# A change to a kernel

A Trainium2 kernel in raw Bass. Each change is traced through the code before it is run; then its result is given, and at the end why.

## The inputs

From the reference program:

~~~python
kernel_name = 'mk_cond_resid_d2_seqx_r2_6278c0'
_drawn_inputs = setup_inputs
def setup_inputs(seed: int=0):
    np.random.seed(seed)
    _w = jnp.asarray
    def _rec_inputs():
        import jax
        import jax.numpy as jnp
        _rk = jax.random.key(seed)
        x = -7.109e-05 + 0.9999 * jax.random.normal(jax.random.fold_in(_rk, 1), (32, 128, 2048), jnp.float32)
        _lenS = 128 - jax.random.randint(jax.random.fold_in(_rk, 7), (32,), 0, max(1, 128 // 4) + 1, jnp.int32)
        _lenS2 = 128 - jax.random.randint(jax.random.fold_in(_rk, 8), (32,), 0, max(1, 128 // 4) + 1, jnp.int32)
        itok_B_0_15 = jax.random.randint(jax.random.fold_in(_rk, 11), (32,), 0, 16, jnp.int32)
        itok_B_3_7 = jax.random.randint(jax.random.fold_in(_rk, 12), (32,), 3, 8, jnp.int32)
        return (x, itok_B_0_15, itok_B_3_7)
    x, itok_B_0_15, itok_B_3_7 = _rec_inputs()
    def _L0_cond_setup():
        import jax, jax.numpy as jnp
        import numpy as np
        B, C, T = (64, 128, 2048)
        S, D = (16, 128)
        key = jax.random.key(seed)
        k1, k2, k3 = jax.random.split(key, 3)
        x = jax.random.normal(k1, (B, C, T), dtype=jnp.float32)
        condition = jax.random.randint(k2, (B,), 0, S, dtype=jnp.int64)
        bound = float(np.sqrt(6.0 / C))
        weights = jax.random.uniform(k3, (S, C, D), dtype=jnp.float32, minval=-bound, maxval=bound)
        return {'x': x, 'condition': condition, 'weights': weights}
    _L0_cond_all = _L0_cond_setup()
    _L0_cond_in = {k: v for k, v in _L0_cond_all.items() if k in ('weights',)}
    del _L0_cond_all
    def _L1_cond_setup():
        import jax, jax.numpy as jnp
        import numpy as np
        MAX_LORAS, OUT, IN = (8, 2048, 2048)
        B, S = (4, 1024)
        key = jax.random.key(seed)
        k1, k2, k3 = jax.random.split(key, 3)
        x = jax.random.normal(k1, (B, S, IN), dtype=jnp.float32)
        weight = jax.random.normal(k2, (MAX_LORAS, OUT, IN), dtype=jnp.float32) * 0.02
        adapter_ids = jax.random.randint(k3, (B,), 0, MAX_LORAS, dtype=jnp.int32)
        return {'x': x, 'weight': weight, 'adapter_ids': adapter_ids}
    _L1_cond_all = _L1_cond_setup()
    _L1_cond_in = {k: v for k, v in _L1_cond_all.items() if k in ('weight',)}
    del _L1_cond_all
    return {'x': x, 'itok_B_0_15': itok_B_0_15, 'itok_B_3_7': itok_B_3_7, 'L0_cond_weights': _L0_cond_in['weights'], 'L1_cond_weight': _L1_cond_in['weight']}
def setup_inputs(seed=0):
    import zlib
    import numpy as np
    out = dict(_drawn_inputs(seed))
    spreads = {}
    factors = {}
    for name, (base, spread) in spreads.items():
        noise = np.random.default_rng([zlib.crc32(name.encode()), seed]).standard_normal(out[name].shape)
        drawn = base * np.exp(spread * noise) if base else spread * noise
        out[name] = jnp.asarray(drawn.astype(out[name].dtype))
    for name, factor in factors.items():
        out[name] = (out[name] * factor).astype(out[name].dtype)
    return out
~~~

## The kernel

This version passes the check below. Parts that the changes do not touch are left out, as marked.

~~~python
from contextlib import ExitStack
import concourse.bass as bass
from concourse import mybir
F32 = mybir.dt.float32
F32R = mybir.dt.float32r
I32 = mybir.dt.int32
ALU = mybir.AluOpType
COPY = mybir.ActivationFunctionType.Copy
AX_X = mybir.AxisListType.X
ds = bass.ds
P = 128
B = 32
T = 2048
NC = 512
CHUNKS = T // NC
STEPS = CHUNKS * B
KB = T // P
SQ = 32
QUAD = P // SQ
PIECES = 4
KP = KB // PIECES
PF = SQ * KP
XF = T // QUAD
OA = NC // SQ
WBUF = KB * NC
HALF = KP * NC // 2
RAMP = 4
AHEAD = 2
FORTH, BACK = (0, 2, 1, 3), (2, 0, 3, 1)
XQ = T // PIECES
EXPERTS = 8
MAXQ = 32
DMA = 16
def build(nc, x, cond, adapter, w0, w1, out):
    ctx = ExitStack()
    with ctx:
        def sb(name, shape, dt=F32):
            return ctx.enter_context(nc.sbuf_tensor(name, shape, dt))
        def ps(name, shape):
            return ctx.enter_context(nc.psum_tensor(name, shape, F32))
        def sem(name):
            return ctx.enter_context(nc.semaphore(name))
        w_high = sb("w_high", [P, 2 * WBUF], F32R)
        w_low = sb("w_low", [P, 2 * WBUF], F32R)
        w_nat = [sb(f"w_nat{s}", [P, OA * PF]) for s in range(2)]
        w_turn = [sb(f"w_turn{s}", [P, KP * NC]) for s in range(2)]
        x_nat = sb("x_nat", [P, QUAD * XF])
        x_turn = sb("x_turn", [P, KB * P])
        x_high = [sb(f"x_high{s}", [P, KB * P], F32R) for s in range(2)]
        x_low = [sb(f"x_low{s}", [P, KB * P], F32R) for s in range(2)]
        z_raw = sb("z_raw", [P, NC])
        z_high = sb("z_high", [P, NC], F32R)
        z_low = sb("z_low", [P, NC], F32R)
        a_full = [sb(f"a_full{s}", [P, P]) for s in range(2)]
        a_high = sb("a_high", [P, P], F32R)
        a_low = sb("a_low", [P, P], F32R)
        out_sb = [sb(f"out_sb{s}", [P, NC]) for s in range(2)]
        ident = sb("ident", [P, P])
        chunk_seq, counting, key_row, not_before, own, before, before_group = (
            w_turn[1][:, i * P:(i + 1) * P] for i in range(7))
        by_group, at_step = a_full[0][:, 0:2 * MAXQ], a_full[1][:]
        small = w_turn[1][:, 13 * P:15 * P]
        score, scores = small[:, 0:1], w_turn[1][:, 9 * P:9 * P + B]
        has = w_turn[1][:, 10 * P:10 * P + B + 1]
        from_last, other, place, in_first, order = (small[:, 32 + i * B:32 + (i + 1) * B] for i in range(5))
        lead = small[0:1, 32 + 5 * B:32 + 5 * B + 8]
        part_i = sb("part_i", [P, 1], I32)
        seq_i = sb("seq_i", [P, 1], I32)
        mine_i = sb("mine_i", [P, 1], I32)
        quad_i = sb("quad_i", [P, 1], I32)
        ids_first = sb("ids_first", [B, B], I32)
        ids_row = sb("ids_row", [P, B], I32)
        cond_i = sb("cond_i", [P, 1], I32)
        expert_i = sb("expert_i", [P, 1], I32)
        best_i = sb("best_i", [P, 1], I32)
        first_e = sb("first_e", [P, 1], I32)
        cols = sb("cols", [P, 16])
        COLS = ["seq", "cond", "result", "group", "first_row", "first_eye", "one",
                "quad", "key", "group_key", "rank", "start", "first", "row", "next_group", "expert"]
        def col(first, last=None):
            return cols[:, COLS.index(first):COLS.index(last or first) + 1]
        SEQ, COND, RESULT, GROUP = range(4)
        step_tab = sb("step_tab", [4, STEPS + 2], I32)
        buffer_tab = sb("buffer_tab", [4, STEPS + 2], I32)
        ROW, EYE, FIRST = range(3)
        group_tab = sb("group_tab", [3, 2 * MAXQ + 2], I32)
        first_row_tab = sb("first_row_tab", [1, 1], I32)
        first_seq_tab = sb("first_seq_tab", [1, 8], I32)
        z_ps = [ps(f"z_ps{s}", [P, NC]) for s in range(RAMP)]
        out_ps = ps("out_ps", [P, NC])
        tab_ps = ps("tab_ps", [P, NC])
        group_ps, group_tab_ps, step_ps = tab_ps[:, 0:1], tab_ps[0:3, P:P + 2 * MAXQ], tab_ps[0:4, 2 * P:2 * P + STEPS]
        ids_first_loaded = sem("ids_first_loaded")
        ids_loaded = sem("ids_loaded")
        own_loaded = sem("own_loaded")
        consts_made = sem("consts_made")
        sort_step = sem("sort_step")
        sort_mm = sem("sort_mm")
        first_known = sem("first_known")
        tables_made = sem("tables_made")
        w_loaded = [sem(f"w_loaded{s}") for s in range(2)]
        w_first_loaded = sem("w_first_loaded")
        w_first_turned = sem("w_first_turned")
        w_first_rounded = sem("w_first_rounded")
        w_first_low = sem("w_first_low")
        w_diag = sem("w_diag")
        w_half_turned = sem("w_half_turned")
        w_turned = sem("w_turned")
        w_rounded = sem("w_rounded")
        w_half_low = sem("w_half_low")
        w_ready = sem("w_ready")
        xq_loaded = [sem(f"xq_loaded{s}") for s in range(RAMP)]
        xq_turned = sem("xq_turned")
        xq_high_made = sem("xq_high_made")
        xq_split = sem("xq_split")
        x_loaded = sem("x_loaded")
        x_turned = sem("x_turned")
        x_high_made = sem("x_high_made")
        x_split = sem("x_split")
        a_loaded = [sem(f"a_loaded{s}") for s in range(2)]
        a_ready = sem("a_ready")
        a_high_made = sem("a_high_made")
        a_split = sem("a_split")
        gemm_done = sem("gemm_done")
        z_copied = sem("z_copied")
        z_split = sem("z_split")
        out_made = sem("out_made")
        out_copied = sem("out_copied")
# ... lines 129 to 133 left out
        END = [slice(h * NC // 2, (h + 1) * NC // 2) for h in range(2)]
        end_ps = z_ps[2:]
        block = ctx.enter_context(nc.Block())
        def store_end(eng, h, at):
            eng.wait_ge(end_copied[h], 1)
            eng.dma_start(bass.AP(out.tensor, at, [[T, P], [1, NC // 2]]), out_sb[1][:, END[h]])\
                .then_inc(end_stored[h], DMA)
            eng.wait_ge(end_stored[h], DMA)
        def by_step(eng, row, t, most, tab=step_tab):
            return eng.value_load(tab[row:row + 1, ds(t, 1)], min_val=0, max_val=most)
        def of_group(eng, row, q, most, least=0):
            return eng.value_load(group_tab[row:row + 1, ds(q, 1)], min_val=least, max_val=most)
        def count_groups(eng):
            return by_step(eng, GROUP, STEPS - 1, MAXQ - 1) + 1
        def load_sequence(eng, b):
            for j in range(QUAD):
                eng.dma_start(x_nat[j * SQ:(j + 1) * SQ, :].rearrange("p (a f) -> p a f", a=QUAD),
                              x[ds(b, 1), :, j * XF:(j + 1) * XF].rearrange("o (a p) f -> p (o a) f", p=SQ))\
                    .then_inc(x_loaded, DMA)
        def load_a(eng, c, s):
            eng.dma_start(a_full[s][:], w0[ds(c, 1), :, :].rearrange("o c d -> (o c) d")).then_inc(a_loaded[s], DMA)
        def matrix_of(eng, t):
            return by_step(eng, COND, t, w0.shape[0] - 1)
        rows = w1.rearrange("e o i -> (e o) i")
        def first_values(engine, tab, most):
            _, values = nc.values_load_multi_w_load_instructions(
                tab, engines=[engine], min_val=0, max_val=most,
                skip_runtime_bounds_check_because="a number masked to eight experts, or a place within 32 sequences")
            return values
        def load_piece(eng, m, row, quads):
            chunk = rows[ds(row, NC), :].rearrange("(a p) i -> p a i", p=SQ)
            for j in quads:
                i0 = j * XF + m * PF
                eng.dma_start(w_nat[m % 2][j * SQ:(j + 1) * SQ, :].rearrange("p (a f) -> p a f", f=PF),
                              chunk[:, :, i0:i0 + PF]).then_inc(w_loaded[m % 2], DMA)
        def load_first_half(eng, row, h, quads, loaded):
            chunk = rows[ds(row, NC), :].rearrange("(a p) i -> p a i", p=SQ)
            some = slice(h * OA // 2, (h + 1) * OA // 2)
            for j in quads:
                eng.dma_start(w_nat[0][j * SQ:(j + 1) * SQ, :].rearrange("p (a f) -> p a f", f=PF)[:, some],
                              chunk[:, some, j * XF:j * XF + PF]).then_inc(loaded, DMA)
        def load_x_quarter(eng, m, s, b, quads):
            for j in quads:
                i0 = j * XF + m * PF
                eng.dma_start(x_nat[j * SQ:(j + 1) * SQ, s * XQ:(s + 1) * XQ].rearrange("p (a f) -> p a f", a=QUAD),
                              x[ds(b, 1), :, i0:i0 + PF].rearrange("o (a p) f -> p (o a) f", p=SQ))\
                    .then_inc(xq_loaded[s], DMA)
        @block.sync
        def _(sp):
            sp.dma_start(ids_first[:], adapter.partition_broadcast(B)).then_inc(ids_first_loaded, DMA)
            sp.dma_start(ids_row[:], adapter.partition_broadcast(P)).then_inc(ids_loaded, DMA)
            sp.dma_start(cond_i[:], bass.AP(cond.tensor, 0, [[0, CHUNKS], [1, B], [1, 1]])).then_inc(own_loaded, DMA)
            sp.dma_start(expert_i[:], bass.AP(adapter.tensor, 0, [[0, CHUNKS], [1, B], [1, 1]])).then_inc(own_loaded, DMA)
            sp.wait_ge(first_known, 1)
            row0 = first_values(mybir.EngineType.SP, first_row_tab[:], rows.shape[0] - NC)[0]
            load_first_half(sp, row0, 0, FORTH[:2], w_first_loaded)
            sp.wait_ge(first_known, 2)
            seqs = first_values(mybir.EngineType.SP, first_seq_tab[:, 0:RAMP], B - 1)
            load_x_quarter(sp, 0, 0, seqs[0], FORTH[:2])
            load_x_quarter(sp, 0, 1, seqs[1], FORTH[:2])
            load_first_half(sp, row0, 1, FORTH[:2], w_loaded[0])
            load_x_quarter(sp, 0, 2, seqs[2], FORTH)
            load_x_quarter(sp, 0, 3, seqs[3], FORTH)
            load_piece(sp, 1, row0, FORTH[:2])
            for m in range(1, PIECES):
                if m > 1:
                    sp.wait_ge(w_turned, m + 1)
                    load_piece(sp, m, row0, FORTH[:2])
                if m == PIECES - 1:
                    sp.wait_ge(tables_made, 2)
                    for s in range(2):
                        load_a(sp, matrix_of(sp, s), s)
                for s in (0, 2):
                    sp.wait_ge(xq_turned, (m - 1) * RAMP + s + 1)
                    load_x_quarter(sp, m, s, seqs[s], FORTH)
            row1 = of_group(sp, ROW, 1, rows.shape[0] - NC)
            b = by_step(sp, SEQ, RAMP, B - 1)
            for m in range(PIECES):
                sp.wait_ge(xq_turned, (PIECES - 1) * RAMP + m + 1)
                load_x_quarter(sp, m, m, b, FORTH)
            b = by_step(sp, SEQ, RAMP + 1, B - 1)
            for m in range(PIECES):
                if m == 1:
                    sp.wait_ge(x_turned, 2 * (RAMP + 1))
                    load_sequence(sp, b)
                sp.wait_ge(w_turned, PIECES + m + 1)
                load_piece(sp, m, row1, FORTH)
            with sp.Fori(2, count_groups(sp)) as q:
                row = of_group(sp, ROW, q, rows.shape[0] - NC)
                for m in range(PIECES):
                    sp.wait_ge(w_turned, q * PIECES + m + 1)
                    load_piece(sp, m, row, FORTH)
            store_end(sp, 1, by_step(sp, RESULT, STEPS - 1, B * P * T - NC) + NC // 2)
        @block.gpsimd
        def _(pool):
            pool.sem_inc(x_split, 2 * RAMP)
            nc.gpsimd.iota(part_i[:], [[0, 1]], channel_multiplier=1).then_inc(consts_made, 1)
            nc.gpsimd.memset(ident[:], 0.0).then_inc(consts_made, 1)
            nc.gpsimd.iota(from_last, [[-1, B]], base=B, channel_multiplier=0,
                           allow_small_or_imprecise_dtypes=True).then_inc(consts_made, 1)
            pool.wait_ge(consts_made, 2)
            nc.gpsimd.affine_select(out=ident[:], in_=ident[:], compare_op=ALU.not_equal, fill=1.0, base=0,
                                    pattern=[[-1, P]], channel_multiplier=1).then_inc(consts_made, 1)
            nc.gpsimd.iota(chunk_seq.rearrange("p (c b) -> p c b", b=B), [[512, CHUNKS], [1, B]], channel_multiplier=0,
                           allow_small_or_imprecise_dtypes=True).then_inc(consts_made, 1)
            nc.gpsimd.iota(counting, [[1, P]], channel_multiplier=0,
                           allow_small_or_imprecise_dtypes=True).then_inc(consts_made, 1)
            pool.wait_ge(consts_made, CONSTS)
            def x_rest(t, s):
                for h in range(2):
                    half = slice(h * T // 2, (h + 1) * T // 2)
                    pool.wait_ge(x_high_made, t * 2 + (h + 1))
                    nc.gpsimd.tensor_tensor(x_low[s][:, half], x_turn[:, half], x_high[s][:, half], ALU.subtract)\
                        .then_inc(x_split, 1)
            def z_rest(t):
                pool.wait_ge(z_copied, 2 * t + 2)
                nc.gpsimd.tensor_tensor(z_low[:], z_raw[:], z_high[:], ALU.subtract).then_inc(z_split, 1)
            def add_eye(s, loads):
                pool.wait_ge(a_loaded[s], loads * DMA)
                nc.gpsimd.tensor_tensor(a_full[s][:], a_full[s][:], ident[:], ALU.add).then_inc(a_ready, 1)
            def a_rest(t, s):
                pool.wait_ge(a_high_made, t + 1)
                nc.gpsimd.tensor_tensor(a_low[:], a_full[s][:], a_high[:], ALU.subtract).then_inc(a_split, 1)
            for m in range(PIECES):
                for s in range(RAMP):
                    part = slice(m * XQ, (m + 1) * XQ)
                    pool.wait_ge(xq_high_made, m * RAMP + s + 1)
                    nc.gpsimd.tensor_tensor(ramp_low[s][:, part], x_turn[:, s * XQ:(s + 1) * XQ], ramp_high[s][:, part],
                                            ALU.subtract).then_inc(xq_split, 1)
                    if (m, s) == (PIECES - 1, 1):
                        a_rest(0, 0)
                        add_eye(1, 1)
                if m == PIECES - 2:
                    add_eye(0, 1)
            z_rest(0)
            a_rest(1, 1)
            add_eye(0, 2)
            z_rest(1)
            a_rest(2, 0)
            z_rest(2)
            add_eye(1, 2)
            a_rest(3, 1)
            z_rest(3)
            add_eye(0, 3)
            a_rest(4, 0)
            with pool.Fori(RAMP // 2, STEPS // 2 - 1) as p:
                for s in (1, 0):
                    t = 2 * p + (2 - s)
                    z_rest(t - 1)
                    x_rest(t + 1, 1 - s)
                    add_eye(s, p + (2 - s))
                    a_rest(t, s)
            z_rest(STEPS - 2)
            add_eye(1, STEPS // 2)
        @block.scalar
        def _(act):
            act.sem_inc(out_copied, 1)
            act.sem_inc(x_loaded, (RAMP + 1) * QUAD * DMA)
            act.sem_inc(x_high_made, 2 * RAMP)
            def load_x(t):
                load_sequence(act, by_step(act, SEQ, t, B - 1))
            def place_of(t):
                return by_step(act, RESULT, t, B * P * T - NC)
            def take_x_half(t, s, h):
                half = slice(h * T // 2, (h + 1) * T // 2)
                act.wait_ge(x_turned, t * 2 + (h + 1))
                nc.scalar.activation(x_high[s][:, half], x_turn[:, half], COPY).then_inc(x_high_made, 1)
            def take_x(t, s):
                for h in range(2):
                    take_x_half(t, s, h)
            def take_z_raw(t, s):
                act.wait_ge(gemm_done, t + 2)
                nc.scalar.activation(z_raw[:], z_ps[s][:], COPY).then_inc(z_copied, 1)
            def take_z_high(s):
                nc.scalar.activation(z_high[:], z_ps[s][:], COPY).then_inc(z_copied, 1)
            def take_z(t, s):
                take_z_raw(t, s)
                take_z_high(s)
            def evict(t, s, stored):
                if stored is not None:
                    act.wait_ge(out_stored[s], stored * DMA)
                act.wait_ge(out_made, t + 1)
                nc.scalar.activation(out_sb[s][:], out_ps[:], COPY).then_inc(out_copied, 1)
            def store(t, s, at):
                act.wait_ge(out_copied, t + 2)
                act.dma_start(bass.AP(out.tensor, at, [[T, P], [1, NC]]), out_sb[s][:]).then_inc(out_stored[s], DMA)
            def take_a(t, s):
                act.wait_ge(a_ready, t + 1)
                nc.scalar.activation(a_high[:], a_full[s][:], COPY).then_inc(a_high_made, 1)
            def beside(t, s, stored, more=True):
                take_z(t - 1, 1 - s)
                if more:
                    take_x(t + 1, 1 - s)
                    load_x(t + 2)
                    act.wait_ge(a_split, t)
                    load_a(act, matrix_of(act, t + 1), 1 - s)
                at = place_of(t - 1)
                evict(t - 1, 1 - s, stored)
                store(t - 1, 1 - s, at)
                if more:
                    take_a(t, s)
# ... lines 335 to 344 left out
            def round_w(m, h):
                if h == 0:
                    act.wait_ge(w_half_turned, m)
                else:
                    act.wait_ge(w_turned, m + 3)
                at = m * KP * NC + h * HALF
                nc.scalar.activation(w_high[:, at:at + HALF], w_turn[m % 2][:, h * HALF:(h + 1) * HALF], COPY)\
                    .then_inc(w_rounded, 1)
            def round_x_quarter(m, s):
                act.wait_ge(xq_turned, m * RAMP + s + 1)
                nc.scalar.activation(ramp_high[s][:, m * XQ:(m + 1) * XQ], x_turn[:, s * XQ:(s + 1) * XQ], COPY)\
                    .then_inc(xq_high_made, 1)
            def round_first(h, i):
                part = slice(i * HALF, (i + 1) * HALF)
                columns = slice(h * NC // 2, (h + 1) * NC // 2)
                return nc.scalar.activation(w_high[:, part].rearrange("p (r o) -> p r o", o=NC)[:, :, columns],
                                            w_turn[0][:, part].rearrange("p (r o) -> p r o", o=NC)[:, :, columns], COPY)
# ... lines 362 to 443 left out
            for h in range(2):
                nc.scalar.activation(z_raw[:, END[h]], z_ps[1][:, END[h]], COPY).then_inc(z_copied, 1)
            at = place_of(STEPS - 1)
            act.wait_ge(out_stored[1], (STEPS // 2 - 1) * DMA)
            act.wait_ge(out_made, STEPS)
            nc.scalar.activation(out_sb[1][:, END[0]], end_ps[0][:, END[0]], COPY).then_inc(end_copied[0], 1)
            store_end(act, 0, at)
            act.wait_ge(out_stored[0], STEPS // 2 * DMA)
        @block.vector
        def _(dve):
            done = [0]
            def link(instruction):
                done[0] += 1
                instruction.then_inc(sort_step, 1)
                dve.wait_ge(sort_step, done[0])
            dve.sem_inc(w_turned, 2)
            dve.sem_inc(x_turned, 2 * RAMP)
            nc.vector.memset(cols[:], 0.0).then_inc(sort_step, 1)
            nc.vector.memset(step_tab[:], 0).then_inc(sort_step, 1)
            done[0] = 2
            dve.wait_ge(consts_made, 1)
            nc.vector.tensor_scalar(seq_i[:], part_i[:], B - 1, None, ALU.bitwise_and).then_inc(sort_step, 1)
            nc.vector.tensor_scalar(quad_i[:], part_i[:], P - B, None, ALU.bitwise_and).then_inc(sort_step, 1)
            nc.vector.tensor_scalar(mine_i[:], part_i[:], EXPERTS - 1, None, ALU.bitwise_and).then_inc(sort_step, 1)
            done[0] += 3
            dve.wait_ge(sort_step, done[0])
            nc.vector.tensor_copy(col("seq"), seq_i[:]).then_inc(sort_step, 1)
            nc.vector.tensor_copy(col("quad"), quad_i[:]).then_inc(sort_step, 1)
            nc.vector.tensor_scalar(col("result"), quad_i[:], float(NC // B), None, ALU.mult).then_inc(sort_step, 1)
            nc.vector.memset(col("one"), 1.0).then_inc(sort_step, 1)
            nc.vector.tensor_copy(has[:, B:B + 1], mine_i[:]).then_inc(sort_step, 1)
            done[0] += 5
            dve.wait_ge(sort_step, done[0])
            link(nc.vector.scalar_tensor_tensor(out=col("result"), in0=col("seq"), scalar=float(P * T),
                                                in1=col("result"), op0=ALU.mult, op1=ALU.add))
            assert done[0] == IDS_KNOWN
            def best_expert(n, ids):
                link(nc.vector.tensor_scalar(has[0:n, 0:B], ids[:], has[0:n, B:B + 1], float(EXPERTS),
                                             ALU.is_equal, ALU.mult))
                link(nc.vector.tensor_reduce(score[0:n], has[0:n], AX_X, ALU.add))
                link(nc.vector.transpose(scores[0:n], score[0:n].to_broadcast([n, B])))
                link(nc.vector.tensor_reduce(best_i[0:n, :], scores[0:n], AX_X, ALU.max))
            def take_best(n):
                link(nc.vector.tensor_scalar(first_e[0:n, :], best_i[0:n, :], EXPERTS - 1, None, ALU.bitwise_and))
            dve.wait_ge(ids_first_loaded, DMA)
            best_expert(B, ids_first)
            nc.vector.tensor_scalar(first_row_tab[:], best_i[0:1, :], EXPERTS - 1, T.bit_length() - 1, ALU.bitwise_and,
                                    ALU.logical_shift_left).then_inc(first_known, 1)
            take_best(B)
            link(nc.vector.tensor_tensor(in_first[0:1], ids_first[0:1, :], first_e[0:1, :].to_broadcast([1, B]),
                                         ALU.is_equal))
            dve.wait_ge(consts_made, CONSTS)
            link(nc.vector.tensor_tensor(order[0:1], in_first[0:1], from_last[0:1], ALU.mult))
            link(nc.vector.max(lead, order[0:1, :]))
            nc.vector.tensor_scalar(first_seq_tab[:], lead, -1.0, float(B), ALU.mult, ALU.add).then_inc(first_known, 1)
            dve.wait_ge(ids_loaded, DMA)
            dve.wait_ge(first_known, 2)
            best_expert(P, ids_row)
            take_best(P)
            link(nc.vector.tensor_tensor(other, ids_row[:], first_e[:].to_broadcast([P, B]), ALU.not_equal))
            link(nc.vector.scalar_tensor_tensor(out=place, in0=ids_row[:], scalar=1.0, in1=other,
                                                op0=ALU.add, op1=ALU.mult))
            link(nc.vector.scalar_tensor_tensor(
                out=key_row.rearrange("p (c b) -> p c b", b=B),
                in0=place.unsqueeze(1).to_broadcast([P, CHUNKS, B]), scalar=float(B),
                in1=chunk_seq.rearrange("p (c b) -> p c b", b=B), op0=ALU.mult, op1=ALU.add))
            link(nc.vector.tensor_tensor(own, key_row, ident[:], ALU.mult))
            link(nc.vector.reduce_sum(col("key"), own, AX_X))
            nc.vector.tensor_scalar(before, key_row, col("key"), None, ALU.is_lt).then_inc(sort_step, 1)
            nc.vector.tensor_tensor(col("group_key"), col("key"), col("seq"), ALU.subtract).then_inc(sort_step, 1)
            nc.vector.tensor_scalar(not_before, key_row, col("key"), None, ALU.is_ge).then_inc(sort_step, 1)
            done[0] += 3
            dve.wait_ge(sort_step, done[0])
            nc.vector.tensor_scalar(before_group, key_row, col("group_key"), None, ALU.is_lt).then_inc(sort_step, 1)
            nc.vector.reduce_sum(col("rank"), before, AX_X).then_inc(sort_step, 1)
            done[0] += 2
            dve.wait_ge(sort_step, done[0])
            link(nc.vector.reduce_sum(col("start"), before_group, AX_X))
            link(nc.vector.tensor_tensor(col("first"), col("rank"), col("start"), ALU.is_equal))
            assert done[0] == RANKED
            def add_identity(n, m, eye):
                squares = bass.AP(w_nat[m % 2], m * KP * PF, [[OA * PF, P], [PF + SQ, KP], [1, SQ]])
                one = ident[:, ds(eye, SQ)].unsqueeze(1).to_broadcast([P, KP, SQ])
                nc.vector.tensor_tensor(squares, squares, one, ALU.add).then_inc(w_diag, 1)
                dve.wait_ge(w_diag, n + 1)
            def turn(m, r0, r1):
                nat = w_nat[m % 2][:].rearrange("p (a r c) -> p r a c", r=KP, c=SQ)
                turned = w_turn[m % 2][:].rearrange("p (r a c) -> p r a c", r=KP, c=SQ)
                return nc.vector.transpose(turned[:, r0:r1], nat[:, r0:r1])
            def turn_fifth_x():
                for m in range(PIECES):
                    dve.wait_ge(xq_loaded[m], (PIECES + 1) * (QUAD * DMA))
                    dve.wait_ge(xq_split, (PIECES - 1) * RAMP + m + 1)
                    part = slice(m * XQ, (m + 1) * XQ)
                    turned = nc.vector.transpose(x_turn[:, part].rearrange("p (k a c) -> p k a c", a=QUAD, c=SQ),
                                                 x_nat[:, part].rearrange("p (a k c) -> p k a c", a=QUAD, c=SQ))
                    if m % 2 == 1:
                        turned.then_inc(x_turned, 1)
            def low_x(i):
                for h in range(2):
                    half = slice(h * T // 2, (h + 1) * T // 2)
                    dve.wait_ge(x_high_made, 2 * (RAMP + i) + h + 1)
                    nc.vector.tensor_tensor(x_low[i][:, half], x_turn[:, half], x_high[i][:, half], ALU.subtract)\
                        .then_inc(x_split, 1)
            def turn_x(t, ahead):
                dve.wait_ge(x_loaded, t * (QUAD * DMA) + (ahead + 1) * (QUAD * DMA))
                for h in range(2):
                    blocks = slice(h * KB // 2, (h + 1) * KB // 2)
                    dve.wait_ge(x_split, t * 2 + (2 * ahead - 1 + h))
                    nc.vector.transpose(x_turn[:].rearrange("p (k a c) -> p k a c", a=QUAD, c=SQ)[:, blocks],
                                        x_nat[:].rearrange("p (a k c) -> p k a c", a=QUAD, c=SQ)[:, blocks])\
                        .then_inc(x_turned, 1)
            def turn_x_quarter(m, s):
                dve.wait_ge(xq_loaded[s], (m + 1) * (QUAD * DMA))
                if m > 0:
                    dve.wait_ge(xq_split, (m - 1) * RAMP + s + 1)
                part = slice(s * XQ, (s + 1) * XQ)
                nc.vector.transpose(x_turn[:, part].rearrange("p (k a c) -> p k a c", a=QUAD, c=SQ),
                                    x_nat[:, part].rearrange("p (a k c) -> p k a c", a=QUAD, c=SQ)).then_inc(xq_turned, 1)
            def low_half(m, h):
                at = m * KP * NC + h * HALF
                dve.wait_ge(w_rounded, 2 * m + h + 1)
                return nc.vector.tensor_tensor(w_low[:, at:at + HALF], w_turn[m % 2][:, h * HALF:(h + 1) * HALF],
                                               w_high[:, at:at + HALF], ALU.subtract)
            def turn_first(h, i):
                some, part = slice(h * OA // 2, (h + 1) * OA // 2), slice(i * KP // 2, (i + 1) * KP // 2)
                nat = w_nat[0][:].rearrange("p (a r c) -> p r a c", r=KP, c=SQ)
                turned = w_turn[0][:].rearrange("p (r a c) -> p r a c", r=KP, c=SQ)
                return nc.vector.transpose(turned[:, part, some], nat[:, part, some])
            def low_first(h):
                columns = slice(h * NC // 2, (h + 1) * NC // 2)
                low, turned, high = (t[:, 0:KP * NC].rearrange("p (r o) -> p r o", o=NC)[:, :, columns]
                                     for t in (w_low, w_turn[0], w_high))
                return nc.vector.tensor_tensor(low, turned, high, ALU.subtract)
            def group_sequences():
                nc.vector.tensor_scalar(at_step, counting, col("rank"), None, ALU.is_equal).then_inc(sort_step, 1)
                dve.wait_ge(own_loaded, 2 * DMA)
                nc.vector.tensor_copy(col("cond"), cond_i[:]).then_inc(sort_step, 1)
                nc.vector.tensor_copy(col("expert"), expert_i[:]).then_inc(sort_step, 1)
                nc.vector.tensor_scalar(col("row"), col("quad"), float(NC // B), None, ALU.mult).then_inc(sort_step, 1)
                nc.vector.tensor_tensor(col("first_eye"), col("quad"), col("first"), ALU.mult).then_inc(sort_step, 1)
                done[0] += 5
                dve.wait_ge(sort_step, done[0])
                link(nc.vector.scalar_tensor_tensor(out=col("row"), in0=col("expert"), scalar=float(T),
                                                    in1=col("row"), op0=ALU.mult, op1=ALU.add))
                nc.vector.tensor_tensor(col("first_row"), col("row"), col("first"), ALU.mult).then_inc(sort_step, 1)
                dve.wait_ge(sort_mm, 1)
                nc.vector.tensor_scalar(col("group"), group_ps, -1.0, None, ALU.add).then_inc(sort_step, 1)
                nc.vector.tensor_copy(col("next_group"), group_ps).then_inc(sort_step, 1)
                done[0] += 3
                dve.wait_ge(sort_step, done[0])
                nc.vector.tensor_scalar(by_group[:, 0:MAXQ], counting[:, 0:MAXQ], col("group"), None,
                                        ALU.is_equal).then_inc(sort_step, 1)
                nc.vector.tensor_scalar(by_group[:, MAXQ:], counting[:, 0:MAXQ], col("next_group"), None,
                                        ALU.is_ge).then_inc(sort_step, 1)
                done[0] += 2
                assert done[0] == GROUPED
            def copy_tables():
                dve.wait_ge(sort_mm, 3)
                nc.vector.tensor_copy(group_tab[:, 0:2 * MAXQ], group_tab_ps).then_inc(tables_made, 1)
                nc.vector.tensor_copy(step_tab[:, 0:STEPS], step_ps).then_inc(tables_made, 1)
                dve.wait_ge(tables_made, 2)
                nc.vector.tensor_scalar(buffer_tab[:], step_tab[:], 1, WBUF.bit_length() - 1, ALU.bitwise_and,
                                        ALU.logical_shift_left).then_inc(tables_made, 1)
            dve.wait_ge(w_first_loaded, QUAD * DMA)
            add_identity(0, 0, 0)
            turn_first(0, 0).then_inc(w_first_turned, 1)
            turn_x_quarter(0, 0)
            turn_first(0, 1).then_inc(w_first_turned, 1)
            turn_x_quarter(0, 1)
            dve.wait_ge(w_first_rounded, 2)
            low_first(0).then_inc(w_first_low, 1)
            dve.wait_ge(w_loaded[0], QUAD * DMA)
            turn_first(1, 0).then_inc(w_first_turned, 1)
            turn_first(1, 1).then_inc(w_turned, 1)
            turn_x_quarter(0, 2)
            dve.wait_ge(w_rounded, 2)
            low_first(1).then_inc(w_ready, 1)
            turn_x_quarter(0, 3)
            group_sequences()
            for m in range(1, PIECES):
                dve.wait_ge(w_loaded[m % 2], (m // 2 + 1) * (QUAD * DMA))
                add_identity(m, m, 0)
                if m >= 2:
                    dve.wait_ge(w_ready, m - 1)
                turn(m, 0, KP // 2).then_inc(w_half_turned, 1)
                turn_x_quarter(m, 0)
                turn(m, KP // 2, KP).then_inc(w_turned, 1)
                if m == 1:
                    turn_x_quarter(m, 1)
                low_half(m, 0).then_inc(w_half_low, 1)
                if m > 1:
                    turn_x_quarter(m, 1)
                low_half(m, 1).then_inc(w_ready, 1)
                turn_x_quarter(m, 2)
# ... lines 639 to 641 left out
            def prepare(q, buf, eye, m):
# ... lines 643 to 645 left out
                low = w_low[:, at:at + KP * NC]
                dve.wait_ge(w_loaded[m % 2], (q * 2 + m // 2 + 1) * (QUAD * DMA))
                add_identity(n, m, eye)
                dve.wait_ge(w_ready, n - 1)
# ... lines 650 to 654 left out
            def turn_ahead(start, end):
                with dve.If(end > start):
                    with dve.Fori(start, end) as t:
                        turn_x(t, 2)
# ... lines 659 to 677 left out
                turn_ahead(7, end)
            def beside(q, buf):
                eye = of_group(dve, EYE, q + 1, P - SQ)
                start = of_group(dve, FIRST, q + MAXQ, STEPS - 1, RAMP)
                end = of_group(dve, FIRST, q + (MAXQ + 1), STEPS - 1, RAMP)
                dve.wait_ge(gemm_done, start + 1)
                for m in range(PIECES):
                    prepare(q + 1, buf, eye, m)
                    if m == 0:
                        turn_x(start, 2)
                    elif m < PIECES - 1:
                        with dve.If(end > start + m):
                            turn_x(start, m + 2)
                    else:
                        turn_ahead(start + m, end)
            beside_first()
            with dve.Fori(1, count_groups(dve) - 1, 2) as q:
                beside(q, 0)
                beside(q + 1, 1)
            last_start = of_group(dve, FIRST, count_groups(dve) + (MAXQ - 1), STEPS - 1, RAMP)
            turn_ahead(last_start, STEPS - 1)
            dve.wait_ge(out_stored[1], (STEPS // 2 - 1) * DMA)
            dve.wait_ge(out_made, STEPS + 1)
            nc.vector.tensor_copy(out_sb[1][:, END[1]], end_ps[1][:, END[1]]).then_inc(end_copied[1], 1)
        @block.tensor
        def _(pe):
            pe.sem_inc(gemm_done, 1)
            def warm_up(times):
                for _ in range(times):
                    nc.tensor.matmul(out_ps[:, 0:P], ident[:], ident[:], start=True, stop=True)
            pe.wait_ge(consts_made, IDENT)
            warm_up(4)
            for done in range(IDS_KNOWN + 1, RANKED, 2):
                pe.wait_ge(sort_step, done)
                warm_up(1)
            pe.wait_ge(sort_step, RANKED)
            nc.tensor.matmul(group_ps, not_before, col("first"), start=True, stop=True).then_inc(sort_mm, 1)
            warm_up(2)
            pe.wait_ge(w_first_turned, 1)
            warm_up(2)
            pe.wait_ge(xq_turned, 1)
            warm_up(1)
            def of_step(t):
                return by_step(pe, GROUP, t, MAXQ - 1), by_step(pe, GROUP, t, WBUF, buffer_tab)
            def high_passes(t, s, q, at, first=0, end=KB):
                for k in range(first, end):
                    if k % (KB // 2) == 0:
                        pe.wait_ge(x_high_made, t * 2 + (1 + 2 * k // KB))
                    if k % KP == 0:
                        pe.wait_ge(w_ready, q * PIECES + (k // KP + 1))
                    xs = x_high[s][:, k * P:(k + 1) * P]
                    nc.tensor.matmul(z_ps[s][:], xs, w_high[:, ds(at + k * NC, NC)], start=(k == 0), stop=False)
                    nc.tensor.matmul(z_ps[s][:], xs, w_low[:, ds(at + k * NC, NC)], start=False, stop=False)
            def low_pass(t, s, at):
                for k in range(KB):
                    if k % (KB // 2) == 0:
                        pe.wait_ge(x_split, t * 2 + (1 + 2 * k // KB))
                    xs = x_low[s][:, k * P:(k + 1) * P]
                    last = nc.tensor.matmul(z_ps[s][:], xs, w_high[:, ds(at + k * NC, NC)],
                                            start=False, stop=(k == KB - 1))
                last.then_inc(gemm_done, 1)
            def by_a(t, copies):
                pe.wait_ge(z_copied, copies)
                pe.wait_ge(a_split, t + 1)
                pe.wait_ge(out_copied, t + 1)
                nc.tensor.matmul(out_ps[:], a_high[:], z_high[:], start=True, stop=False)
                nc.tensor.matmul(out_ps[:], a_low[:], z_high[:], start=False, stop=False)
                pe.wait_ge(z_split, t + 1)
                nc.tensor.matmul(out_ps[:], a_high[:], z_low[:], start=False, stop=True).then_inc(out_made, 1)
            def step(t, s):
                q, at = of_step(t)
                high_passes(t, s, q, at)
                by_a(t - 1, t * 2)
                low_pass(t, s, at)
            def end_by_a():
                pe.wait_ge(a_ready, STEPS)
                for h in range(2):
                    pe.wait_ge(z_copied, 2 * STEPS - 1 + h)
                    nc.tensor.matmul(end_ps[h][:, END[h]], a_full[1][:], z_raw[:, END[h]], start=True, stop=True)\
                        .then_inc(out_made, 1)
            def x_by_w(xs, ws, m, s, stop=False):
                for k in range(m * KP, (m + 1) * KP):
                    if ws is w_high and xs is ramp_high and k % (KP // 2) == 0:
                        pe.wait_ge(w_rounded, 2 * k // KP + 1)
                    if ws is w_low and m > 0 and k % KP == 0:
                        pe.wait_ge(w_half_low, m)
                    if ws is w_low and k % KP == (KP // 2 if m > 0 else 0):
                        pe.wait_ge(w_ready, m + 1)
                    last = nc.tensor.matmul(z_ps[s][:], xs[s][:, k * P:(k + 1) * P], ws[:, k * NC:(k + 1) * NC],
                                            start=(k == 0 and ws is w_high and xs is ramp_high),
                                            stop=(stop and k == KB - 1))
                return last
            def high_high(m, s):
                pe.wait_ge(xq_high_made, m * RAMP + s + 1)
                x_by_w(ramp_high, w_high, m, s)
            def low_high(m, s):
                pe.wait_ge(xq_split, m * RAMP + s + 1)
                x_by_w(ramp_low, w_high, m, s)
            def high_low(m, s):
                return x_by_w(ramp_high, w_low, m, s, stop=True)
            def ramp_piece(m, s):
                high_high(m, s)
                low_high(m, s)
                return high_low(m, s)
            def first_by_half(xs, ws, h, s, k0, k1, start=False):
                columns = slice(h * NC // 2, (h + 1) * NC // 2)
                for k in range(k0, k1):
                    nc.tensor.matmul(z_ps[s][:, columns], xs[s][:, k * P:(k + 1) * P],
                                     ws[:, k * NC + h * NC // 2:k * NC + (h + 1) * NC // 2],
                                     start=(start and k == 0), stop=False)
            def first_high(h, s):
                pe.wait_ge(xq_high_made, s + 1)
                pe.wait_ge(w_first_rounded, 2 * h + 1)
                first_by_half(ramp_high, w_high, h, s, 0, KP // 2, start=(h == 0))
                if h == 0:
                    pe.wait_ge(w_first_rounded, 2)
                else:
                    pe.wait_ge(w_rounded, 2)
                first_by_half(ramp_high, w_high, h, s, KP // 2, KP)
            def first_low(h, s):
                pe.wait_ge(xq_split, s + 1)
                first_by_half(ramp_low, w_high, h, s, 0, KP)
# ... lines 800 to 807 left out
                first_high(1, s)
                first_low(1, s)
            pe.wait_ge(w_ready, 1)
            for s in range(2):
                first_by_half(ramp_high, w_low, 1, s, 0, KP)
            for s in range(2, RAMP):
                ramp_piece(0, s)
            pe.wait_ge(sort_step, GROUPED)
            nc.tensor.matmul(group_tab_ps, col("first_row", "one"), by_group, start=True, stop=True).then_inc(sort_mm, 1)
            nc.tensor.matmul(step_ps, col("seq", "group"), at_step, start=True, stop=True).then_inc(sort_mm, 1)
            for s in range(2):
                high_high(1, s)
                low_high(1, s)
            for s in range(2):
                high_low(1, s)
            for s in range(2, RAMP):
                ramp_piece(1, s)
            for m in range(2, PIECES - 1):
                for s in range(RAMP):
                    ramp_piece(m, s)
            pe.wait_ge(tables_made, 3)
            q, at = of_step(RAMP)
            for s in range(RAMP):
                ramp_piece(PIECES - 1, s).then_inc(gemm_done, 1)
                if s > 0:
                    by_a(s - 1, 2 * s)
            high_passes(RAMP, 0, q, at)
            by_a(RAMP - 1, 2 * RAMP)
            low_pass(RAMP, 0, at)
            step(RAMP + 1, 1)
            with nc.Fori(RAMP // 2 + 1, STEPS // 2, engines=(mybir.EngineType.PE,), hint_back_edge=True) as p:
                step(2 * p, 0)
                step(2 * p + 1, 1)
            end_by_a()
IDENT, CONSTS = 4, 6
IDS_KNOWN = 11
RANKED = 36
GROUPED = 47
_INS = ["x", "itok_B_0_15", "itok_B_3_7", "L0_cond_weights", "L1_cond_weight"]
def kernel(**inputs):
    import numpy as np
    import concourse.bacc as bacc
    from concourse.bass_utils import run_bass_kernel_spmd
    nc = bacc.Bacc("TRN2", target_bir_lowering=False, num_devices=1, dynamic_dma_scratch_size=1024)
    arrays, args = {}, []
    for name in _INS:
        a = np.ascontiguousarray(inputs[name])
        arrays[f"in_{name}"] = a
        args.append(nc.dram_tensor(f"in_{name}", a.shape, mybir.dt.from_np(a.dtype), kind="ExternalInput").ap())
    args.append(nc.dram_tensor("out", (B, P, T), F32, kind="ExternalOutput").ap())
    build(nc, *args)
    r = run_bass_kernel_spmd(nc, [arrays], core_ids=[0])
    return r.results[0]["out"]
~~~

## The check

Each version is built for the chip and then run in the instruction-level simulator with its race detector on. The run must end, and the outputs must be finite and agree with the reference within bounds. A version can fail by a data race, a semaphore race, a deadlock, NaN or inf, wrong values, a read of memory that it has not written, or a refusal by the build. The simulator fills memory that was never written with NaN and refuses most reads of bytes that still belong to an earlier tile. The race detector takes semaphore waits and drains, with what follows from them, as order. Queue order serves between TensorE's matmuls and transposes, except in the row-tile case below; on another engine it does not order a compute instruction's write after an earlier compute instruction's read, whatever the distance. It also counts as data races, when nothing orders them, two engines on one PSUM bank and 32-partition quadrant, reads included; two matmuls from different row tiles of one tiling mode into one bank and quadrant; and two Pool instructions in which different Q7 cores both read or both write the same 16 partitions, the cores being counted from each operand's start partition. A wait on an engine's compute instruction covers its earlier compute instructions. Most reads of SBUF or PSUM bytes last written under another tensor's name are refused, padding included.

## Change 1, to the kernel above

~~~diff
--- before.py
+++ after.py
@@ -70,8 +70,8 @@
         quad_i = sb("quad_i", [P, 1], I32)
         ids_first = sb("ids_first", [B, B], I32)
         ids_row = sb("ids_row", [P, B], I32)
-        cond_i = sb("cond_i", [P, 1], I32)
-        expert_i = sb("expert_i", [P, 1], I32)
+        cond_i = sb("cond_i", [1, B], I32)
+        own_row = z_raw[0:1, 0:2 * P]
         best_i = sb("best_i", [P, 1], I32)
         first_e = sb("first_e", [P, 1], I32)
         cols = sb("cols", [P, 16])
@@ -89,6 +89,7 @@
         z_ps = [ps(f"z_ps{s}", [P, NC]) for s in range(RAMP)]
         out_ps = ps("out_ps", [P, NC])
         tab_ps = ps("tab_ps", [P, NC])
+        own_ps = tab_ps[:, 2:4]
         group_ps, group_tab_ps, step_ps = tab_ps[:, 0:1], tab_ps[0:3, P:P + 2 * MAXQ], tab_ps[0:4, 2 * P:2 * P + STEPS]
         ids_first_loaded = sem("ids_first_loaded")
         ids_loaded = sem("ids_loaded")
@@ -182,8 +183,7 @@
         def _(sp):
             sp.dma_start(ids_first[:], adapter.partition_broadcast(B)).then_inc(ids_first_loaded, DMA)
             sp.dma_start(ids_row[:], adapter.partition_broadcast(P)).then_inc(ids_loaded, DMA)
-            sp.dma_start(cond_i[:], bass.AP(cond.tensor, 0, [[0, CHUNKS], [1, B], [1, 1]])).then_inc(own_loaded, DMA)
-            sp.dma_start(expert_i[:], bass.AP(adapter.tensor, 0, [[0, CHUNKS], [1, B], [1, 1]])).then_inc(own_loaded, DMA)
+            sp.dma_start(cond_i[:], bass.AP(cond.tensor, 0, [[B, 1], [1, B]])).then_inc(own_loaded, DMA)
             sp.wait_ge(first_known, 1)
             row0 = first_values(mybir.EngineType.SP, first_row_tab[:], rows.shape[0] - NC)[0]
             load_first_half(sp, row0, 0, FORTH[:2], w_first_loaded)
@@ -500,6 +500,11 @@
             dve.wait_ge(first_known, 2)
             best_expert(P, ids_row)
             take_best(P)
+            dve.wait_ge(own_loaded, DMA)
+            for i, ids in enumerate((cond_i, ids_row)):
+                nc.vector.tensor_copy(own_row[:, i * P:(i + 1) * P].rearrange("o (c b) -> o c b", b=B),
+                                      ids[0:1, :].unsqueeze(1).to_broadcast([1, CHUNKS, B])).then_inc(sort_step, 1)
+            done[0] += 2
             link(nc.vector.tensor_tensor(other, ids_row[:], first_e[:].to_broadcast([P, B]), ALU.not_equal))
             link(nc.vector.scalar_tensor_tensor(out=place, in0=ids_row[:], scalar=1.0, in1=other,
                                                 op0=ALU.add, op1=ALU.mult))
@@ -577,9 +582,9 @@
                 return nc.vector.tensor_tensor(low, turned, high, ALU.subtract)
             def group_sequences():
                 nc.vector.tensor_scalar(at_step, counting, col("rank"), None, ALU.is_equal).then_inc(sort_step, 1)
-                dve.wait_ge(own_loaded, 2 * DMA)
-                nc.vector.tensor_copy(col("cond"), cond_i[:]).then_inc(sort_step, 1)
-                nc.vector.tensor_copy(col("expert"), expert_i[:]).then_inc(sort_step, 1)
+                dve.wait_ge(sort_mm, 2)
+                nc.vector.tensor_copy(col("cond"), own_ps[:, 0:1]).then_inc(sort_step, 1)
+                nc.vector.tensor_copy(col("expert"), own_ps[:, 1:2]).then_inc(sort_step, 1)
                 nc.vector.tensor_scalar(col("row"), col("quad"), float(NC // B), None, ALU.mult).then_inc(sort_step, 1)
                 nc.vector.tensor_tensor(col("first_eye"), col("quad"), col("first"), ALU.mult).then_inc(sort_step, 1)
                 done[0] += 5
@@ -587,7 +592,7 @@
                 link(nc.vector.scalar_tensor_tensor(out=col("row"), in0=col("expert"), scalar=float(T),
                                                     in1=col("row"), op0=ALU.mult, op1=ALU.add))
                 nc.vector.tensor_tensor(col("first_row"), col("row"), col("first"), ALU.mult).then_inc(sort_step, 1)
-                dve.wait_ge(sort_mm, 1)
+                dve.wait_ge(sort_mm, 3)
                 nc.vector.tensor_scalar(col("group"), group_ps, -1.0, None, ALU.add).then_inc(sort_step, 1)
                 nc.vector.tensor_copy(col("next_group"), group_ps).then_inc(sort_step, 1)
                 done[0] += 3
@@ -599,7 +604,7 @@
                 done[0] += 2
                 assert done[0] == GROUPED
             def copy_tables():
-                dve.wait_ge(sort_mm, 3)
+                dve.wait_ge(sort_mm, 5)
                 nc.vector.tensor_copy(group_tab[:, 0:2 * MAXQ], group_tab_ps).then_inc(tables_made, 1)
                 nc.vector.tensor_copy(step_tab[:, 0:STEPS], step_ps).then_inc(tables_made, 1)
                 dve.wait_ge(tables_made, 2)
@@ -711,6 +716,9 @@
                 pe.wait_ge(sort_step, done)
                 warm_up(1)
             pe.wait_ge(sort_step, RANKED)
+            for i in range(2):
+                nc.tensor.matmul(own_ps[:, i:i + 1], own_row[:, i * P:(i + 1) * P], col("one")[0:1, :],
+                                 start=True, stop=True).then_inc(sort_mm, 1)
             nc.tensor.matmul(group_ps, not_before, col("first"), start=True, stop=True).then_inc(sort_mm, 1)
             warm_up(2)
             pe.wait_ge(w_first_turned, 1)
@@ -841,8 +849,8 @@
             end_by_a()
 IDENT, CONSTS = 4, 6
 IDS_KNOWN = 11
-RANKED = 36
-GROUPED = 47
+RANKED = 38
+GROUPED = 49
 _INS = ["x", "itok_B_0_15", "itok_B_3_7", "L0_cond_weights", "L1_cond_weight"]
 def kernel(**inputs):
     import numpy as np
~~~

### Trace

1. Hunks in order.
- Declarations: `cond_i` shrinks from [P, 1] to [1, B]. `expert_i` goes. `own_row = z_raw[0:1, 0:2 * P]` is a view of 256 fp32 words on partition 0 of `z_raw`.
- PSUM: `own_ps = tab_ps[:, 2:4]`, in the bank of `group_ps` (column 0), `group_tab_ps` (128..191) and `step_ps` (256..383).
- SP: two scattered loads become one of `cond` into `cond_i`; `own_loaded` now ends at 16.
- Vector, sort: a wait on `own_loaded` and two copies into `own_row`, adding 2 to `sort_step`.
- `group_sequences`: waits `sort_mm` 2, reads `own_ps[:, 0:1]` and `own_ps[:, 1:2]`; the later wait goes from 1 to 3.
- `copy_tables`: `sort_mm` 3 becomes 5.
- TensorE: two K=1 matmuls into `own_ps` before the `group_ps` matmul, each adding 1 to `sort_mm`.
- Constants: `RANKED` 38, `GROUPED` 49.

2. The load. The source `[[B, 1], [1, B]]` has shape [1, 32] and matches `cond_i` [1, 32], int32 to int32, on SP. One DMA gives 16, and `dve.wait_ge(own_loaded, DMA)` asks for exactly that. All the bytes of `cond_i` are in place before the copy. `ids_row[0:1, :]` was awaited by `dve.wait_ge(ids_loaded, DMA)` before `best_expert(P, ids_row)`. Closed.

3. Values in `own_row`. Each copy broadcasts 32 ids over 4 chunks: output [1, 4, 32] from `unsqueeze(1).to_broadcast([1, CHUNKS, B])`. Element c·32+b gets ids[b]. The removed loads put id p mod 32 on partition p, the same arrangement. i=0 writes words 0..127 (cond), i=1 writes 128..255 (adapter). Vector casts int32 to fp32, and ids below 16 are exact. Closed.

4. Counts. The passing code asserts 36 at ranking. Two unlinked increments plus `done[0] += 2` make 38. In `group_sequences` the increments are 5 (at_step, cond, expert, row, first_eye), 1 link, 3, and 2, in all 11; 38 + 11 = 49. Both asserts hold. The next `link` waits for `done[0]` including the two copies. The TensorE warm-up loop now runs over 12, 14, ..., 36, all reachable, all raised by Vector alone. Closed.

5. The matmuls. `own_row[:, i * P:(i + 1) * P]` is lhsT [1, 128], `col("one")[0:1, :]` is rhs [1, 1], output [128, 1]. Both operands are fp32 in SBUF starting at partition 0, and the output is fp32 in PSUM. Result m is own_row[m]·1. `pe.wait_ge(sort_step, RANKED)` stands before them, so `own_row` and `cols` are written. `col("one")` was memset to 1.0 early. Closed.

6. Does sharing a bank with `start=True` spoil data? The Trainium skill's PSUM page says that the first matmul of a group clears written bits over the bank, not data. Each of these matmuls is a whole group and overwrites its own column: 2, then 3, then 0. Nothing accumulates across them, so the values of `own_ps` survive the `group_ps` matmul. Closed as to values.

7. Can ScalarE's use of `z_raw` collide with `own_row`? `take_z_raw(t, s)` waits `gemm_done` at t + 2. TensorE starts it at 1 with `pe.sem_inc(gemm_done, 1)`, and the next raise comes from `ramp_piece(PIECES - 1, s)`, which follows the own matmuls on TensorE. A wait on that instruction covers the earlier ones, so the readers of `own_row` are finished, and the Vector writes precede them. The first reads of `z_raw` by Pool follow ScalarE's write. Closed as far as the printed lines show; some ScalarE lines are left out.

8. Can the Vector read of `own_ps` overlap a TensorE write in that bank? TensorE issues, with no wait between them:
 - matmul into column 2, `sort_mm` becomes 1;
 - matmul into column 3, `sort_mm` becomes 2;
 - `nc.tensor.matmul(group_ps, not_before, col("first"), ...)` into column 0, `sort_mm` becomes 3.
 Vector runs `dve.wait_ge(sort_mm, 2)` and then `tensor_copy(col("cond"), own_ps[:, 0:1])` and the copy for `expert`. The value 2 proves the two own matmuls complete, not the third. All four quadrants of the `tab_ps` bank are written by the group matmul and read by the copies.

9. Does another wait order them? The group matmul would have to wait for the copies: its last wait is `sort_step` 38, raised before `group_sequences`, so no. The copies would have to follow the group matmul: the next Vector wait that proves it is `dve.wait_ge(sort_mm, 3)`, which stands after both copies. Earlier Vector waits before `group_sequences()` are `w_first_loaded`, `xq_loaded`, `w_first_rounded`, `w_loaded[0]` and `w_rounded`. These are raised by DMAs and ScalarE. The printed feeders hang on semaphores raised by Vector, such as `first_known`, `w_turned` and `xq_turned`. No printed line makes any of them follow a TensorE instruction later than the own matmuls. The left-out ScalarE lines are not guessed at.
 In time the group matmul is likely over long before Vector reaches the copies, but elapsed time is not order. The skill's PSUM page asks for guarding by bank and quadrant rather than by address, so the disjoint columns 0 and 2..3 do not help.

10. The remaining waits. `sort_mm` 3 before the `group_ps` reads covers all three matmuls. The two table matmuls wait for `sort_step` 49, after the Vector reads, so those are ordered. `copy_tables` waits 5 = 2 + 1 + 2. The warm-ups go to `out_ps`, another bank. Closed.

11. Weighing. Values, counts, shapes and the lifetime of `z_raw` all hold. The one fault is the wait of 2 where the third matmul into the same bank is still unordered against Vector's two reads. A detector working by waits would report it whatever the timing. The forecast is a data race: the PSUM bank conflict between the `group_ps` matmul and the copy into `col("cond")`.

Verdict before the run: it fails with a data race (chance of passing: 8 in 100).

### Result

The version failed with a data race.

~~~text
PsumBankConflict: PSUM bank conflict (core 0): DVE READ(tab_ps) and the earlier PE WRITE(tab_ps) both use PSUM bank 5, partitions 0-31, and nothing orders them: the earlier instruction is PE instruction #20 and engine DVE is only synchronized with PE instructions through #19.
Prior Instruction I-2340 :  PE Matmult out=[dt.float32@tab_ps_set:[[512, 128], [1, 1]]] in=[dt.float32@cols_set+12:[[16, 128], [1, 1]], dt.float32@w_turn1_set+384:[[2048, 128], [1, 128]]] start_tensor_calc=True stop_tensor_calc=True tile_size=(128, 128) tile_position=(0, 0)  update:S[sort_mm]++1
Current Instruction I-1628 : DVE TensorCopy wait:S[sort_mm]>=2 out=[dt.float32@cols_set+1:[[16, 128], [1, 1]]] in=[dt.float32@tab_ps_set+2:[[512, 128], [1, 1]]]  update:S[sort_step]++1
~~~

## Trying a fix

Steps 8 and 9 already found this fault: PE instruction #20 is the `group_ps` matmul, third to raise `sort_mm`, while DVE's `wait:S[sort_mm]>=2` synchronizes it only through #19, so its `tab_ps` read in bank 5 stays unordered.

~~~diff
--- before.py
+++ after.py
@@ -583,5 +583,5 @@
             def group_sequences():
                 nc.vector.tensor_scalar(at_step, counting, col("rank"), None, ALU.is_equal).then_inc(sort_step, 1)
-                dve.wait_ge(sort_mm, 2)
+                dve.wait_ge(sort_mm, 3)
                 nc.vector.tensor_copy(col("cond"), own_ps[:, 0:1]).then_inc(sort_step, 1)
                 nc.vector.tensor_copy(col("expert"), own_ps[:, 1:2]).then_inc(sort_step, 1)
~~~

A count of 3 proves both own matmuls and the `group_ps` matmul complete before either copy. The two table matmuls wait for `sort_step` 49, after all these reads, so the bank is then quiet. That third matmul needs only `sort_step` 38, raised before `group_sequences`, so no deadlock arises. The later wait for 3 becomes redundant, and no count changes. The remaining risk is a second fault around `z_raw`, where some ScalarE lines are left out; it appears small. Chance of passing: 92 in 100.

The patched version passed the check.

The run confirms that the wait of 3 removes the race and that no second fault shows behind it; the patched version was not run on a chip. The patch cures the fault. It gives up only the chance for the two copies to overlap the `group_ps` matmul, and keeps the whole change. The later `dve.wait_ge(sort_mm, 3)` is now redundant but harmless.

## Why change 1 failed

The deciding rule is in the check's statement: two engines on one PSUM bank and quadrant are a race unless ordered. The Trainium skill's PSUM page likewise guards by bank and quadrant, not by address.

Before the change, `cond` and `expert` came from SBUF tensors. Vector first read `tab_ps` behind a wait of 1, when the `group_ps` matmul was the only one issued into that bank. The change added two reads ahead of that wait.

On a chip the conflict is real: the page reports an error and wrong data when two engines meet in one bank and quadrant. Here Vector work lies between, so an actual overlap is unlikely; not run.

The trace in hindsight. The forecast was right, and for the reported pair. Steps 8 and 9 decided it. Step 9's list of earlier Vector waits leaves out `w_diag` in `add_identity(0, 0, 0)`, which Vector raises itself; its conclusion stands. The counts of steps 4 and 10 hold on recount. Steps 7 and 9 rested partly on left-out ScalarE lines; the message settles step 9 by naming the last PE instruction that Vector was synchronized with. The pass of the patched version, whose one difference is the wait, settles in the simulator the doubts on `own_row` in `z_raw`, on the K=1 matmuls and on the constants.

To carry over. When results are added to a PSUM bank that other matmuls also write, check for each reader on another engine that every matmul into that bank and quadrant is ordered against the read: either it is complete before the read, or it starts only after the read is complete. Matmuls into columns that the reader does not touch count too.
